# A change to a kernel

A Trainium2 kernel in raw Bass. Each change is traced through the code before it is run; then its result is given, and at the end why.

## The inputs

The reference program's inputs, by name, type and shape:

~~~text
x: float32 [8, 256, 128]
ctx_1024: float32 [8, 256, 128]
L0_attn_w_qkv: float32 [384, 128]
L0_attn_b_qkv: float32 [384]
L0_attn_w_out: float32 [128, 128]
L0_attn_b_out: float32 [128]
L0_xattn_gamma_x: float32 [128]
L0_xattn_beta_x: float32 [128]
L0_xattn_gamma_l: float32 [128]
L0_xattn_beta_l: float32 [128]
L0_xattn_Wq: float32 [128, 512]
L0_xattn_Wkv: float32 [128, 1024]
L0_xattn_Wo: float32 [512, 128]
L0_ffn_router_w: float32 [8, 128]
L0_ffn_W1: float32 [8, 128, 512]
L0_ffn_b1: float32 [8, 512]
L0_ffn_W2: float32 [8, 512, 128]
L0_ffn_b2: float32 [8, 128]
~~~

## The kernel

This version passes the check below. Parts that the changes do not touch are left out, as marked.

~~~python
import math
from contextlib import ExitStack
import numpy as np
import concourse.bass as bass
from concourse import mybir
ALU = mybir.AluOpType
ACT = mybir.ActivationFunctionType
AX = mybir.AxisListType.X
F32 = mybir.dt.float32
F16 = mybir.dt.float16
BF16 = mybir.dt.bfloat16
I32 = mybir.dt.int32
P = 128
NB, S, D = 8, 256, 128
NT = NB * S // P
NH, DH = 16, 8
XH, XD = 8, 64
INNER = XH * XD
KC = 2 * S // P
NE, FF = 8, 512
FC = FF // P
# ... lines 22 to 29 left out
def shape_constants():
    c = np.zeros((P, C_END), np.float32)
    c[:, C_ID:C_ID + P] = np.eye(P)
    half = XD // 2
# ... lines 34 to 45 left out
class Step:
    def __init__(self, t=None, r=None):
        self.t = t
        if r is None:
            self.f, self.a, self.b, self.c = t + 1, t, t - 1, t - 2
            self.F, self.A, self.B, self.C = (0 <= n < NB for n in (t + 1, t, t - 1, t - 2))
        else:
            self.f, self.a, self.b, self.c = r + 3, r + 2, r + 1, r
            self.F = self.A = self.B = self.C = True
            self.t = None
# ... lines 56 to 67 stand in the diff
        u += ["oT", "att"] * self.A + ["pT3", "o2T0", "o2T1", "xo"] * self.B
        return u
    def use(self, name):
        here = self.uses()
        at = here.index(name)
        bank = at % 2
        local = at // 2
        def rises(t):
            n = len(Step(t).uses())
            return (n + 1 - bank) // 2
        if self.t is not None:
            return bank, sum(rises(t) for t in range(-1, self.t)) + local
        before = sum(rises(t) for t in range(-1, 2))
        return bank, self.r * rises(2) + (before + local)
def each_step(engine, body):
    for t in (-1, 0, 1):
        body(Step(t))
    with engine.Fori(0, 5) as r:
        body(Step(r=r))
    for t in (7, 8, 9):
        body(Step(t))
def wait(engine, sem, value):
    if not isinstance(value, int) or value > 0:
        engine.wait_ge(sem, value)
def build(nc, x, ctx_in, wqkv, bqkv, wout, bout, gam, wq, wk, wks, wv, wo, wr, w1, b1, w2, b2, cst, sel, out):
    ctx = ExitStack()
    with ctx:
        def sb(name, shape, dt=F32):
            return ctx.enter_context(nc.sbuf_tensor(name, shape, dt))
        def pb(name, shape, dt=F32):
            return ctx.enter_context(nc.psum_tensor(name, shape, dt))
        def sem(name):
            return ctx.enter_context(nc.semaphore(name))
        xs = sb("xs", [P, NT, D])
        cx = sb("cx", [P, NT, D])
        vall = sb("vall", [P, NT, D])
        y3 = vall
        yT = cx[:, :, :].rearrange("p t d -> p (t d)")
# ... lines 106 to 110 left out
        gam_s = sb("gam_s", [P, 4])
        wq_s = sb("wq_s", [P, INNER])
        wk_s = sb("wk_s", [P, INNER])
        wks_s = sb("wks_s", [P, INNER])
        wv_s = sb("wv_s", [P, INNER])
# ... lines 116 to 132 left out
        mv2 = sb("mv2", [P, 4, 2])
        var4 = sb("var4", [P, 4])
        lv4 = sb("lv4", [P, 4])
        rs4 = sb("rs4", [P, 4])
        xn = sb("xn", [P, 2, D])
        xnT = sb("xnT", [P, S])
        qk = sb("qk", [P, 2, 2 * D])
        ss = sb("ss", [P, 2, 2, NH])
        l2 = sb("l2", [P, 2, 2, NH])
        qn = sb("qn", [P, 2, 2, D])
        sq = qn[:, :, :, :].rearrange("p k c d -> p k (c d)")
# ... lines 144 to 146 left out
        X = sb("X", [P, NH, 2, S])
        L = sb("L", [P, NH, 2, S])
        ncol = sb("ncol", [P, NH, 2])
        rcol = sb("rcol", [P, NH, 2])
        vp = sb("vp", [P, NH, 2, DH + 2])
        aoT = sb("aoT", [P, 4, S])
        den = sb("den", [P, 2, NH])
        rden = sb("rden", [P, 2, NH])
        o = sb("o", [P, 2, D])
        oT = sb("oT", [P, S])
        cn = sb("cn", [P, 2, D])
        cT = sb("cT", [P, S])
# ... lines 159 to 172 stand in the diff
        mT = sb("mT", [XH, S], BF16)
        E = sb("E", [P, 2, KC, S])
        sel_f = E[:, :, :, :].rearrange("p a b c -> p (a b c)")[0:XH, 0:XH * P]
        rpv = sb("rpv", [P, 2, 4])
        oh = sb("oh", [XD + 1, 4, S])
        o2 = sb("o2", [P, 2, INNER])
        o2T = sb("o2T", [P, 4, S])
        yn = sb("yn", [P, 2, D])
        yTs = sb("yTs", [P, S])
        Xf = X[:, :, :, :].rearrange("p a b c -> p (a b c)")
        w1_s = Xf[:, 0:NE * FF].rearrange("p (e f) -> p e f", e=NE)
        w2_s = Xf[:, NE * FF:2 * NE * FF].rearrange("p (e c d) -> p e c d", e=NE, c=FC)
# ... lines 185 to 188 left out
        G = Lf[:, 2 * NT * P:4 * NT * P].bitcast(BF16).rearrange("p (r q) -> p r q", r=4)
        o2f = o2[:, :, :].rearrange("p a b -> p (a b)")
        probs, tmp8, hot = (o2f[:, n * NT * NE:(n + 1) * NT * NE].rearrange("p (t e) -> p t e", t=NT) for n in range(3))
        hotb = o2f[:, 768:768 + NT * NE // 2].bitcast(BF16).rearrange("p (t e) -> p t e", t=NT)
        dest = o2f[:, 832:832 + NT].bitcast(I32)
        r16 = o2f[:, 848:848 + 6 * NT].rearrange("p (n t) -> p n t", n=6)
        eqd = o2f[:, 512:512 + 2 * P].rearrange("p (r q) -> p r q", r=2)
        zero = aoT[:, :, :].rearrange("p g q -> p (g q)")[:, 0:CAP]
# ... lines 197 to 204 stand in the diff
        psW = pb("psW", [P, 2, 512])
        psC = pb("psC", [P, 2, 512])
        psS = pb("psS", [P, KC, S])
        psA = pb("psA", [P, 512])
        psP = pb("psP", [P, 512])
        psAg = psA[:, :].rearrange("p (g q) -> p g q", g=2)
        psPh = psP[:, :].rearrange("p (h q) -> p h q", h=2)
        ring = [psC[:, 0, :], psC[:, 1, :], psS[:, 0:2, :].rearrange("p a b -> p (a b)"),
                psS[:, 2:4, :].rearrange("p a b -> p (a b)")]
        psR = psA[:, 0:NT * NE].rearrange("p (t e) -> p t e", t=NT)
        x_loaded, ctx_loaded, attn_w_loaded = sem("x_loaded"), sem("ctx_loaded"), sem("attn_w_loaded")
        xattn_w_loaded, exp_b_loaded, exp_w_loaded = sem("xattn_w_loaded"), sem("exp_b_loaded"), sem("exp_w_loaded")
        dve_consts = sem("dve_consts")
        x_var_ready, x_rs_ready = sem("x_var_ready"), sem("x_rs_ready")
        work_filled = [sem(f"work_filled{n}") for n in range(2)]
        work_read = [sem(f"work_read{n}") for n in range(2)]
        xn_ready, ss_ready, l2_ready, stack_ready = sem("xn_ready"), sem("ss_ready"), sem("l2_ready"), sem("stack_ready")
        cos_done, clip_done, ln_done, diff_done = sem("cos_done"), sem("clip_done"), sem("ln_done"), sem("diff_done")
        act_chain, kern_done, vp_ready, av_done = sem("act_chain"), sem("kern_done"), sem("vp_ready"), sem("av_done")
        ao_stored, o_ready, oh_stored = sem("ao_stored"), sem("o_ready"), sem("oh_stored")
# ... lines 225 to 231 stand in the diff
        zeroed, scattered = sem("zeroed"), sem("scattered")
        xin_loaded = [sem(f"xin_loaded{n}") for n in range(4)]
        xinT_filled, xinT_ready = sem("xinT_filled"), sem("xinT_ready")
        h_filled, h_stored, y_filled, y_stored = sem("h_filled"), sem("h_stored"), sem("y_filled"), sem("y_stored")
        gathered, final_ready, out_done = sem("gathered"), sem("final_ready"), sem("out_done")
        y_saved = [sem(f"y_saved{n}") for n in range(2)]
        block = ctx.enter_context(nc.Block())
        def W(s, name):
            bank, n = s.use(name)
            return bank, n, psW[:, bank, :]
        blocks = [(0, blk) for blk in range(4)] + [(e, 0) for e in range(1, NE)]
        def store_hidden(eng, m, first):
# ... lines 244 to 247 left out
            for c in range(first, FC, 2):
                eng.wait_ge(h_filled, FC * m + c + 1)
                dst, src, bias = hT[m % 2][:, c, 0:width], ring[c][:, 0:width], b1_s[:, e, c:c + 1]
                if first == 0:
                    eng.activation(dst, src, ACT.Relu, bias=bias).then_inc(h_even, 1)
                else:
                    eng.tensor_scalar(dst, src, bias, 0.0, ALU.add, ALU.max).then_inc(h_odd, 1)
        h_even, h_odd = sem("h_even"), sem("h_odd")
        ybank = [psP[:, :], psW[:, 1, :]]
        @block.sync
        def _(sp):
            sp.dma_start(xs[:, :, :], x.rearrange("(t p) d -> p t d", p=P)).then_inc(x_loaded, 16)
            for dst, src in ((cst_s, cst), (wqkv_s, wqkv), (bqkv_s, bqkv), (wout_s, wout), (bout_s, bout)):
                sp.dma_start(dst[:, :], src).then_inc(attn_w_loaded, 16)
            sp.dma_start(cx[:, :, :], ctx_in.rearrange("(t p) d -> p t d", p=P)).then_inc(ctx_loaded, 16)
            for dst, src in ((gam_s, gam), (wk_s, wk), (wks_s, wks), (wv_s, wv), (wq_s, wq), (sel_f, sel), (wr_s, wr)):
                sp.dma_start(dst if dst is sel_f else dst[:, :], src).then_inc(xattn_w_loaded, 16)
            sp.dma_start(wo_s[:, :, :], wo.rearrange("(c p) d -> p c d", p=P)).then_inc(xattn_w_loaded, 16)
            sp.dma_start(b1_s[:, :, :], b1.rearrange("p (e c) -> p e c", e=NE)).then_inc(exp_b_loaded, 16)
            sp.dma_start(b2_s[:, :], b2).then_inc(exp_b_loaded, 16)
            sp.wait_ge(dve_consts, 1)
# ... lines 269 to 290 stand in the diff
                if e > 4:
                    sp.wait_ge(xinT_filled, e - 4)
                row = (e - 1) * CAP
                sp.dma_start(xin[:, r, 0:2, :], x_slots[row:row + 2 * P, :].rearrange("(c p) d -> p c d", p=P))\
                  .then_inc(xin_loaded[r], 16)
                sp.dma_start(xin[0:CAP - 2 * P, r, 2, :], x_slots[row + 2 * P:row + CAP, :]).then_inc(xin_loaded[r], 16)
            for e in range(1, NE):
                r = e % 2
                sp.wait_ge(y_stored, 4 + e)
# ... lines 300 to 302 left out
                sp.dma_start(y_slots[row + 2 * P:row + CAP, :], yo[0:CAP - 2 * P, r, 2, :]).then_inc(y_saved[r], 16)
            out_v = out.rearrange("(t p) d -> p t d", p=P)
            for n in range(4):
                sp.wait_ge(final_ready, n + 1)
                sp.dma_start(out_v[:, 4 * n:4 * n + 4, :], xs[:, 4 * n:4 * n + 4, :]).then_inc(out_done, 16)
            sp.wait_ge(out_done, 64)
            for r in range(2):
                sp.wait_ge(y_saved[r], 32 * len(range(r or 2, NE, 2)))
            sp.wait_ge(zeroed, 16 * 7)
# ... lines 312 to 323 stand in the diff
            for t in range(NT):
                pool.indirect_dma_start(x_slots, bass.IndirectOffsetOnAxis(ap=dest[:, t:t + 1], axis=0),
                                        y3[:, t, :], None, bounds_check=SLOTS - 1, oob_is_err=False)\
                    .then_inc(scattered, 16)
            for r in range(2):
                pool.wait_ge(y_saved[r], 32 * len(range(r or 2, NE, 2)))
            pool.wait_ge(y_stored, 4)
            for t in range(NT):
                pool.indirect_dma_start(res[:, t, :], None, y_slots,
                                        bass.IndirectOffsetOnAxis(ap=dest[:, t:t + 1], axis=0),
                                        bounds_check=SLOTS - 1, oob_is_err=False).then_inc(gathered, 16)
        @block.scalar
        def _(act):
# ... lines 337 to 341 left out
            def head(s, h):
                act.wait_ge(scores_done, s.b * XH + h + 1)
                wait(act, pv_done, s.b * XH + h - 1)
                act.activation(E[:, h % 2, :, :], psS[:, :, :], ACT.Exp).then_inc(exps_done, 1)
            def store_head(s, h):
                act.wait_ge(pv_done, s.b * XH + h + 1)
                if h >= 4:
                    bank, u, _ = W(s, f"pT{h // 2 - 2}")
                    act.wait_ge(work_filled[bank], u + 1)
                act.activation(oh[:, h % 4, :], psPh[0:XD + 1, h % 2, :], ACT.Copy).then_inc(oh_stored, 1)
            def inv_std(c, var, rs, value):
                act.wait_ge(var, value)
                act.activation(lv4[:, c:c + 2], var4[:, c:c + 2], ACT.Ln)
# ... lines 355 to 367 stand in the diff
                        act.wait_ge(clip_done, s.a * 8 + 2 * g + 2)
                        act.activation(L[:, hs, :, :], X[:, hs, :, :], ACT.Ln, bias=1.0)
                        act.activation(X[:, hs, :, :], X[:, hs, :, :], ACT.Ln, bias=1.0, scale=-1.0)\
# ... lines 371 to 387 stand in the diff
                        act.wait_ge(diff_done, s.a * 4 + g + 1)
                        xg = X[:, 4 * g:4 * g + 4, :, :]
                        act.activation(xg, xg, ACT.Tanh, scale=0.25).then_inc(act_chain, 1)
                    for g in range(4):
                        act.wait_ge(act_chain, s.a * 12 + g + 1)
                        xg = X[:, 4 * g:4 * g + 4, :, :]
# ... lines 394 to 399 left out
                def kernel_value(g):
                    act.wait_ge(act_chain, s.a * 12 + 8 + g + 1)
                    xg = X[:, 4 * g:4 * g + 4, :, :]
                    act.activation(xg, xg, ACT.Exp, scale=DECAY).then_inc(kern_done, 1)
# ... lines 404 to 427 left out
        def norm_pair(dve, dst, src, mean, rs, done):
            for c in range(2):
                last = dve.tensor_scalar(dst(c), src(c), mean(c), rs(c), ALU.subtract, ALU.mult)
            last.then_inc(done, 1)
        @block.vector
        def _(dve):
            dve.memset(zero[:, :], 0.0).then_inc(dve_consts, 1)
# ... lines 435 to 450 left out
            dve.tensor_scalar(lnvar[:, :], mv[:, :, 1], LN_EPS, None, ALU.add).then_inc(x_var_ready, 1)
# ... lines 452 to 455 left out
            dve.tensor_copy(sel_s[:, :], sel_f).then_inc(dve_consts, 1)
            dve.wait_ge(x_rs_ready, 1)
            def flat(ap):
                return ap.rearrange("p a b -> p (a b)")
            def body(s):
                def filled(name):
# ... lines 462 to 467 stand in the diff
                              lambda c: lnrs[:, bass.ds(2 * s.f + c, 1)], xn_ready)
                if s.B:
# ... lines 470 to 475 stand in the diff
                if s.B:
# ... lines 477 to 548 stand in the diff
                if s.F:
                    dve.wait_ge(l2_ready, s.f + 1)
                    for kind in range(2):
                        dve.tensor_tensor(
                            qn[:, kind, :, :].rearrange("p c (h d) -> p c h d", h=NH),
                            qk[:, :, kind * D:kind * D + D].rearrange("p c (h d) -> p c h d", h=NH),
                            l2[:, :, kind, :].rearrange("p c (h a) -> p c h a", a=1).to_broadcast([P, 2, NH, DH]), ALU.mult)
                    dve.drain()
                    def twice(ap):
                        return ap.rearrange("p g (a d) -> p g a d", a=1).to_broadcast([P, 2 * NH, 2, DH])
                    for kind in range(2):
                        unit = qn[:, kind, :, :].rearrange("p c (h d) -> p (c h) d", h=NH)
                        high = stack[:, kind, :, 0:3:2, :] if kind == 0 else stack[:, kind, :, 0:2, :]
                        dve.tensor_copy(high, twice(unit))
                    dve.drain()
                    for kind in range(2):
                        unit = qn[:, kind, :, :].rearrange("p c (h d) -> p (c h) d", h=NH)
                        low = stack[:, kind, :, 1:4:2, :] if kind == 0 else stack[:, kind, :, 2:4, :]
                        last = dve.tensor_tensor(low, twice(unit), twice(stack[:, kind, :, 0, :]), ALU.subtract)
                    last.then_inc(stack_ready, 1)
                if s.B:
                    for n in range(2 * XH):
                        read, w = filled(f"mx{n}")
                        dve.tensor_reduce(out=mx[:, n % 2, n // 2:n // 2 + 1], in_=w, op=ALU.max, axis=AX).then_inc(read, 1)
                    dve.drain()
                    dve.tensor_scalar(negm[:, :, :], mx[:, :, :], -1.0, None, ALU.mult).then_inc(negm_ready, 1)
                if s.F:
                    for name, dst in (("qS", qT), ("kS", kT)):
                        read, w = filled(name)
                        dve.tensor_copy(dst[:, :, :].rearrange("p a b -> p (a b)"), w.bitcast(F16)).then_inc(read, 1)
                if s.B:
                    read, w = filled("mT")
                    dve.tensor_copy(mT[:, :], w[0:XH, :].bitcast(BF16)[:, 0:S]).then_inc(read, 1)
                def norm_heads(n):
                    read, w = filled(f"pT{n}")
                    heads = w[:, 0:4 * (XD + 1)].rearrange("p (h q d) -> p h q d", h=2, q=2)
                    dve.reciprocal(rpv[:, n % 2, :].rearrange("p (h q) -> p h q", h=2), heads[:, :, :, XD])
                    dve.drain()
                    dst = o2[:, :, 2 * n * XD:(2 * n + 2) * XD].rearrange("p q (h d) -> p h q d", h=2)
                    dve.tensor_tensor(dst, heads[:, :, :, 0:XD],
                                      rpv[:, n % 2, :].rearrange("p (h q a) -> p h q a", h=2, a=1).to_broadcast([P, 2, 2, XD]),
                                      ALU.mult).then_inc(read, 1)
                def statistics(c, sources, scale, shift, ready):
                    dve.drain()
                    for n, src in enumerate(sources):
                        dve.bn_stats(st2[:, c + n, :], src)
                    dve.drain()
                    for n in range(2):
# ... lines 597 to 616 stand in the diff
                            dve.wait_ge(cos_done, s.f * 8 + 2 * g + pair + 1)
                            dve.tensor_scalar(X[:, 4 * g + 2 * pair:4 * g + 2 * pair + 2, :, :].rearrange("p a b c -> p (a b c)"),
# ... lines 619 to 629 stand in the diff
                    norm_heads(1)
                if s.A:
                    aos = []
                    for q in range(2):
                        read, w = filled(f"ao{q}")
                        aos.append((read, w.rearrange("p (h d) -> p h d", h=NH)))
                        dve.tensor_scalar(den[:, q, :], aos[q][1][:, :, DH + 1], 1e-12, None, ALU.mult)
                    dve.drain()
                    for q in range(2):
                        dve.tensor_tensor(den[:, q, :], den[:, q, :], aos[q][1][:, :, DH], ALU.max)
# ... lines 640 to 642 left out
                    for q in range(2):
                        dve.tensor_tensor(o[:, q, :].rearrange("p (h d) -> p h d", h=NH), aos[q][1][:, :, 0:DH],
                                          rden[:, q, :].rearrange("p (h a) -> p h a", a=1).to_broadcast([P, NH, DH]),
                                          ALU.mult).then_inc(aos[q][0], 1)
# ... lines 647 to 649 left out
                if s.A:
                    read, w = filled("oT")
                    dve.tensor_copy(oT[:, :], w[:, 0:S]).then_inc(read, 1)
                    read, w = filled("att")
                    xa = xs[:, bass.ds(2 * s.a, 2), :]
                    dve.tensor_tensor(xa, xa,
                                      w[:, 0:S].rearrange("p (c d) -> p c d", c=2), ALU.add).then_inc(read, 1)
                    statistics(0, [flat(xs[:, bass.ds(2 * s.a + c, 1), :]) for c in range(2)],
                               1.0 + LN_EPS, LN_EPS * LN_EPS, x1_var_ready)
                if s.B:
                    norm_heads(3)
                    for n in range(2):
                        read, w = filled(f"o2T{n}")
                        dve.tensor_copy(o2T[:, 2 * n:2 * n + 2, :].rearrange("p a b -> p (a b)"), w).then_inc(read, 1)
                    read, w = filled("xo")
                    xo_t = xs[:, bass.ds(2 * s.b, 2), :]
                    dve.tensor_tensor(xo_t, xo_t, w[:, 0:S].rearrange("p (c d) -> p c d", c=2), ALU.add).then_inc(read, 1)
# ... lines 667 to 734 left out
            def store_inputs(m):
                e = blocks[m][0]
                dve.wait_ge(xinT_filled, e)
                if e > 2:
                    dve.wait_ge(h_filled, FC * (m - 1))
# ... lines 740 to 761 left out
            for n in range(4):
                dve.wait_ge(gathered, 16 * NT) if n == 0 else None
                dve.tensor_tensor(xs[:, 4 * n:4 * n + 4, :], xs[:, 4 * n:4 * n + 4, :],
                                  res[:, 4 * n:4 * n + 4, :], ALU.add).then_inc(final_ready, 1)
        @block.tensor
        def _(pe):
            pe.wait_ge(attn_w_loaded, 80)
            pe.wait_ge(dve_consts, 2)
            def body(s):
                def fill(name):
                    bank, u, w = W(s, name)
                    wait(pe, work_read[bank], u)
                    return work_filled[bank], w
                def stored(name):
                    bank, u, _ = W(s, name)
                    pe.wait_ge(work_read[bank], u + 1)
                def turn(name, src, ready, value):
                    pe.wait_ge(ready, value)
                    full, w = fill(name)
# ... lines 781 to 790 stand in the diff
                        if c == 0:
                            stored("xnT")
# ... lines 793 to 798 stand in the diff
                            stored("ctxT")
# ... lines 800 to 826 stand in the diff
                        mm = pe.matmul(w[:, c * NE:(c + 1) * NE], yTs[:, c * P:(c + 1) * P], wr_s[:, :],
# ... lines 828 to 838 stand in the diff
                        full, w = fill(name)
                        wv_ = w.bitcast(F16).rearrange("p (g c t) -> p g c t", g=4, c=2)
                        for g in range(4):
                            for c in range(2):
                                src = stack[:, kind, c * NH + 4 * g:c * NH + 4 * g + 4, :, :].rearrange("p h s d -> p (h s d)")
                                mm = pe.transpose(wv_[:, g, c, :], src, id16[:, :])
                        mm.then_inc(full, 1)
                if s.B:
                    pe.wait_ge(negm_ready, s.b + 1)
                    full, w = fill("mT")
                    for c in range(2):
                        mm = pe.transpose(w[0:XH, :].bitcast(BF16)[:, c * P:(c + 1) * P], negm[:, c, :], idb[:, :])
                    mm.then_inc(full, 1)
                def scores(h):
# ... lines 853 to 863 stand in the diff
                    pe.wait_ge(exps_done, s.b * XH + h + 1)
                    wait(pe, oh_stored, s.b * XH + h)
                    for c in range(KC):
                        mm = pe.matmul(psPh[0:XD + 1, h % 2, :], V[:, c, h, :], E[:, h % 2, c, :],
                                       start=(c == 0), stop=(c == KC - 1))
                    mm.then_inc(pv_done, 1)
                def attention(g):
                    pe.wait_ge(vp_ready, s.a * 4 + g + 1)
                    wait(pe, ao_stored, s.a * 4 + g - 1)
                    for c in range(2):
                        for j in range(4):
                            h = 4 * g + j
                            mm = pe.matmul(psAg[32 * j:32 * j + DH + 2, g % 2, :], vp[:, h, c, :], X[:, h, c, :],
                                           start=(c == 0), stop=(c == 1), tile_position=(0, 32 * j))
                    mm.then_inc(av_done, 1)
                def cosines(g, pair):
                    if g == 0 and pair == 0:
                        stored("kS")
                    wait(pe, clip_done, s.f * 8 + 2 * g + pair)
                    for c in range(2):
                        for m in range(2):
                            j = 2 * pair + m
                            rows = slice(32 * j, 32 * j + 32)
                            mm = pe.matmul(psC[:, m, c * S:(c + 1) * S], kT[rows, g, c * P:(c + 1) * P], qT[rows, g, :],
# ... lines 888 to 894 stand in the diff
                    full, w = fill(f"pT{n}")
                    for m in range(2):
                        for q in range(2):
                            at = (2 * m + q) * (XD + 1)
                            mm = pe.transpose(w[:, at:at + XD + 1], oh[:, (2 * n + m) % 4, q * P:(q + 1) * P],
                                              ident[0:XD + 1, 0:XD + 1])
                    mm.then_inc(full, 1)
                for g in range(4):
                    if s.A:
# ... lines 904 to 916 left out
                if s.A:
                    pe.wait_ge(ao_stored, s.a * 4 + 4)
                    for q in range(2):
                        full, w = fill(f"ao{q}")
                        for g in range(4):
                            mm = pe.transpose(w[:, g * P:(g + 1) * P], aoT[:, g, q * P:(q + 1) * P], ident)
                        mm.then_inc(full, 1)
# ... lines 924 to 1075 left out
~~~

## The check

Each version is built for the chip and then run in the instruction-level simulator with its race detector on. The run must end, and the outputs must be finite and agree with the reference within bounds. A version can fail by a data race, a semaphore race, a deadlock, NaN or inf, wrong values, a read of memory that it has not written, or a refusal by the build. The simulator fills memory that was never written with NaN and refuses most reads of bytes that still belong to an earlier tile.

## Change 1, to the kernel above

~~~diff
--- before.py
+++ after.py
@@ -56,12 +56,9 @@
             self.r = r
     def uses(self):
         u = []
-        u += ["xnT"] * self.F + ["ctxT"] * self.B
-        u += [f"qkv{c}" for c in range(2)] * self.F
-        u += [f"kx{n}" for n in range(4)] * self.B + [f"v{n}" for n in range(2)] * self.B
-        u += ["yT"] * self.C + ["latT"] * self.B
-        u += ["v2", "v3", "q0", "q1", "kl0", "kl1"] * self.B
-        u += ["logits"] * self.C
+        u += ["latT"] * self.B + ["xnT"] * self.F + ["ctxT", "q0", "q1"] * self.B
+        u += ["qkv0", "qkv1"] * self.F + ["kl0", "kl1", "kx0", "kx1", "kx2", "kx3"] * self.B
+        u += ["yT", "logits"] * self.C
         u += [f"mx{n}" for n in range(2 * XH)] * self.B
         u += ["qS", "kS"] * self.F + ["mT"] * self.B
         u += ["pT0", "pT1"] * self.B + ["ao0", "ao1"] * self.A + ["pT2"] * self.B
@@ -159,14 +156,10 @@
         ln = sb("ln", [P, 2, D])
         lT = sb("lT", [P, S])
         kcs = sb("kcs", [P, 4, 2, S])
-        k1 = sb("k1", [P, 4, 2 * S], F16)
-        k2 = sb("k2", [P, 4, 2 * S], F16)
-        q1 = sb("q1", [P, 4, S], F16)
-        q2 = sb("q2", [P, 4, S], F16)
-        KS = sb("KS", [P, XH, 2 * S], F16)
-        QQ = sb("QQ", [P, 2, XH, S], F16)
-        Q1 = QQ[:, 0]
-        Q2 = QQ[:, 1]
+        kf = sb("kf", [P, 4, 2 * S])
+        qf = sb("qf", [P, 4, S])
+        kb = sb("kb", [P, 4, 2 * S], BF16)
+        qb = sb("qb", [P, 4, S], BF16)
         V = sb("V", [P, KC, XH, XD + 1])
         mx = sb("mx", [P, 2, XH])
         negm = sb("negm", [P, 2, XH], BF16)
@@ -197,8 +190,7 @@
         zb = sb("zb", [P, P], BF16)
         xin = E[:, :, :, :].rearrange("p a b c -> p (a b c)")[:, 0:4 * 3 * D].rearrange("p (r c d) -> p r c d", r=4, c=3)
         xinT = kcs[:, :, :, :].rearrange("p a b c -> p (a b c)")[:, 0:2 * CAP].rearrange("p (r s) -> p r s", r=2)
-        hT = [KS[:, :, :].rearrange("p a b -> p (a b)").bitcast(F32).rearrange("p (c s) -> p c s", c=FC),
-              QQ[:, :, :, :].rearrange("p k a b -> p (k a b)").bitcast(F32).rearrange("p (c s) -> p c s", c=FC)]
+        hT = [kf, sb("hT1", [P, FC, 2 * S])]
         yo = o2T[:, :, :].rearrange("p a b -> p (a b)")[:, 0:2 * 3 * D].rearrange("p (r c d) -> p r c d", r=2, c=3)
         x_slots = nc.dram_tensor("x_slots", (SLOTS, D), F32, kind="Internal").ap()
         y_slots = nc.dram_tensor("y_slots", (SLOTS, D), F32, kind="Internal").ap()
@@ -225,7 +217,8 @@
         x1_var_ready, x1_rs_ready = sem("x1_var_ready"), sem("x1_rs_ready")
         x2_var_ready, x2_rs_ready = sem("x2_var_ready"), sem("x2_rs_ready")
         cn_ready, ln_ready, yn_ready = sem("cn_ready"), sem("ln_ready"), sem("yn_ready")
-        split_ready, stacked = sem("split_ready"), sem("stacked")
+        qf_ready, kl_ready, kx_ready, kqb_ready = sem("qf_ready"), sem("kl_ready"), sem("kx_ready"), sem("kqb_ready")
+        v_filled, v_stored = sem("v_filled"), sem("v_stored")
         negm_ready, scores_done, exps_done, pv_done = sem("negm_ready"), sem("scores_done"), sem("exps_done"), sem("pv_done")
         lg_sub, lg_exp, pbc_ready, prow_filled, prow_ready = sem("lg_sub"), sem("lg_exp"), sem("pbc_ready"), sem("prow_filled"), sem("prow_ready")
         g_ready, g_used, rank_done, dest_ready = sem("g_ready"), sem("g_used"), sem("rank_done"), sem("dest_ready")
@@ -269,22 +262,9 @@
             for n in range(NE - 1):
                 rows = x_slots[n * CAP:(n + 1) * CAP, :].rearrange("a d -> (a d)").rearrange("(p f) -> p f", p=P)
                 sp.dma_start(rows, zero[:, :]).then_inc(zeroed, 16)
-            def body(s):
-                if s.t == 8:
-                    sp.wait_ge(av_done, 4 * NB)
-                    sp.dma_start(w1_s, w1.rearrange("e p f -> p e f")).then_inc(exp_w_loaded, 16)
-                    sp.dma_start(w2_s, w2.rearrange("e (c p) d -> p e c d", p=P)).then_inc(exp_w_loaded, 16)
-                if not s.B:
-                    return
-                sp.wait_ge(split_ready, s.b + 1)
-                wait(sp, scores_done, s.b * XH)
-                for dst, low, high in ((KS[:, :, :], k1, k2), (Q1, q1, q1), (Q2, q2, q2)):
-                    heads = dst.rearrange("p (c two) n -> p two c n", two=2)
-                    for two in range(2):
-                        for half, src in ((0, low), (1, high)):
-                            sp.dma_start(heads[64 * half:64 * half + 64, two], src[64 * two:64 * two + 64, :, :])\
-                              .then_inc(stacked, 16)
-            each_step(sp, body)
+            sp.wait_ge(av_done, 4 * NB)
+            sp.dma_start(w1_s, w1.rearrange("e p f -> p e f")).then_inc(exp_w_loaded, 16)
+            sp.dma_start(w2_s, w2.rearrange("e (c p) d -> p e c d", p=P)).then_inc(exp_w_loaded, 16)
             sp.wait_ge(scattered, 16 * NT)
             for e in range(1, NE):
                 r = (e - 1) % 4
@@ -312,12 +292,22 @@
         @block.gpsimd
         def _(pool):
             def body(s):
-                if not s.A:
-                    return
+                def round_heads(dst, src, ready):
+                    pool.wait_ge(ready, s.b + 1)
+                    pool.drain()
+                    pool.tensor_scalar(dst, src, 1.0, None, ALU.mult).then_inc(kqb_ready, 1)
                 for g in range(4):
-                    pool.wait_ge(ln_done, s.a * 4 + g + 1)
-                    pool.tensor_tensor(X[:, 4 * g:4 * g + 4, :, :], X[:, 4 * g:4 * g + 4, :, :],
-                                       L[:, 4 * g:4 * g + 4, :, :], ALU.subtract).then_inc(diff_done, 1)
+                    if s.A:
+                        pool.wait_ge(ln_done, s.a * 4 + g + 1)
+                        pool.tensor_tensor(X[:, 4 * g:4 * g + 4, :, :], X[:, 4 * g:4 * g + 4, :, :],
+                                           L[:, 4 * g:4 * g + 4, :, :], ALU.subtract).then_inc(diff_done, 1)
+                    if s.B and g == 0:
+                        round_heads(qb[:, :, :], qf[:, :, :], qf_ready)
+                        round_heads(kb[:, :, S:2 * S], kf[:, :, S:2 * S], kl_ready)
+                    if s.B and g == 1:
+                        pool.wait_ge(kx_ready, s.b + 1)
+                        pool.tensor_tensor(kf[:, :, 0:S], kcs[:, :, 0, :], kcs[:, :, 1, :], ALU.add)
+                        round_heads(kb[:, :, 0:S], kf[:, :, 0:S], kx_ready)
             each_step(pool, body)
             pool.wait_ge(dest_ready, 1)
             pool.wait_ge(zeroed, 16 * 7)
@@ -355,13 +345,13 @@
                 act.drain()
                 act.activation(rs4[:, c:c + 2], lv4[:, c:c + 2], ACT.Exp, scale=-0.5).then_inc(rs, 1)
             def body(s):
-                def value_tile(n):
-                    bank, u, w = W(s, f"v{n}")
+                def value_tiles(n):
                     if n == 0:
                         wait(act, pv_done, s.b * XH)
-                    act.wait_ge(work_filled[bank], u + 1)
-                    act.activation(V[:, n, :, 0:XD], w.rearrange("p (h d) -> p h d", h=XH), ACT.Copy)\
-                       .then_inc(work_read[bank], 1)
+                    act.wait_ge(v_filled, 2 * s.b + n + 1)
+                    act.activation(V[:, 2 - 2 * n:4 - 2 * n, :, 0:XD],
+                                   psS[:, :, :].rearrange("p (t c) (h d) -> p t (c h) d", t=2, d=XD), ACT.Copy)\
+                       .then_inc(v_stored, 1)
                 for g in range(4):
                     if s.A:
                         hs = slice(4 * g, 4 * g + 4)
@@ -371,17 +361,13 @@
                            .then_inc(ln_done, 1)
                     if g == 0 and s.C:
                         inv_std(2, x2_var_ready, x2_rs_ready, s.c + 1)
-                    if g == 1 and s.B:
-                        value_tile(0)
-                        value_tile(1)
+                    if g < 2 and s.B:
+                        value_tiles(g)
                     if g == 1 and s.F:
                         act.wait_ge(ss_ready, s.f + 1)
                         act.activation(l2[:, :, :, :], ss[:, :, :, :], ACT.Ln)
                         act.drain()
                         act.activation(l2[:, :, :, :], l2[:, :, :, :], ACT.Exp, scale=-0.5).then_inc(l2_ready, 1)
-                    if g == 2 and s.B:
-                        value_tile(2)
-                        value_tile(3)
                 if s.A:
                     act.preload_act_table_set(TA_TABLE)
                     for g in range(4):
@@ -462,6 +448,10 @@
                     bank, u, w = W(s, name)
                     dve.wait_ge(work_filled[bank], u + 1)
                     return work_read[bank], w
+                if s.B:
+                    dve.wait_ge(x1_rs_ready, s.b + 1)
+                    norm_pair(dve, lambda c: ln[:, c, :], lambda c: flat(xs[:, bass.ds(2 * s.b + c, 1), :]),
+                              lambda c: mv2[:, c, 0:1], lambda c: rs4[:, c:c + 1], ln_ready)
                 if s.F:
                     norm_pair(dve, lambda c: xn[:, c, :], lambda c: flat(xs[:, bass.ds(2 * s.f + c, 1), :]),
                               lambda c: flat(mv[:, bass.ds(2 * s.f + c, 1), 0:1]),
@@ -470,6 +460,9 @@
                     norm_pair(dve, lambda c: cn[:, c, :], lambda c: flat(cx[:, bass.ds(2 * s.b + c, 1), :]),
                               lambda c: flat(mv[:, bass.ds(NT + 2 * s.b + c, 1), 0:1]),
                               lambda c: lnrs[:, bass.ds(NT + 2 * s.b + c, 1)], cn_ready)
+                    read, w = filled("latT")
+                    dve.tensor_scalar(lT[:, :], w[:, 0:S], gam_s[:, 2:3], gam_s[:, 3:4], ALU.mult, ALU.add)\
+                       .then_inc(read, 1)
                 if s.F:
                     read, w = filled("xnT")
                     dve.tensor_copy(xnT[:, :], w[:, 0:S]).then_inc(read, 1)
@@ -477,72 +470,45 @@
                     read, w = filled("ctxT")
                     dve.tensor_scalar(cT[:, :], w[:, 0:S], gam_s[:, 0:1], gam_s[:, 1:2], ALU.mult, ALU.add)\
                        .then_inc(read, 1)
+                    for n in range(2):
+                        read, w = filled(f"q{n}")
+                        dve.tensor_scalar(qf[:, 2 * n:2 * n + 2, :].rearrange("p a b -> p (a b)"), w,
+                                          XD ** -0.5, None, ALU.mult).then_inc(read, 1)
+                    dve.drain().then_inc(qf_ready, 1)
                 if s.F:
                     for c in range(2):
                         read, w = filled(f"qkv{c}")
                         dve.tensor_tensor(qk[:, c, :], w[:, 0:2 * D], bqkv_s[:, 0:2 * D], ALU.add)
                         dve.tensor_tensor(flat(vall[:, bass.ds(2 * s.f + c, 1), :]), w[:, 2 * D:3 * D],
                                           bqkv_s[:, 2 * D:3 * D], ALU.add).then_inc(read, 1)
-                    dve.drain()
-                    dve.tensor_tensor(sq[:, :, :], qk[:, :, :], qk[:, :, :], ALU.mult)
-                    dve.drain()
-                    dve.tensor_reduce(out=ss[:, :, :, :].rearrange("p c k h -> p (c k h)"),
-                                      in_=sq[:, :, :].rearrange("p c (g d) -> p (c g) d", d=DH), op=ALU.add, axis=AX)
-                    dve.drain()
-                    dve.tensor_scalar(ss[:, :, :, :], ss[:, :, :, :], 1e-24, None, ALU.max).then_inc(ss_ready, 1)
-                if s.B:
+                if s.B:
+                    for n in range(2):
+                        read, w = filled(f"kl{n}")
+                        dve.tensor_copy(kf[:, 2 * n:2 * n + 2, S:2 * S], w.rearrange("p (a b) -> p a b", a=2))\
+                           .then_inc(read, 1)
+                    dve.drain().then_inc(kl_ready, 1)
                     for n in range(4):
                         read, w = filled(f"kx{n}")
                         dve.tensor_tensor(kcs[:, n, :, :].rearrange("p a b -> p (a b)"), w, rope, ALU.mult)\
                            .then_inc(read, 1)
+                    dve.drain().then_inc(kx_ready, 1)
+                if s.F:
+                    dve.drain()
+                    dve.tensor_tensor(sq, qk[:, :, :], qk[:, :, :], ALU.mult)
+                    dve.drain()
+                    dve.tensor_reduce(out=ss[:, :, :, :].rearrange("p c k h -> p (c k h)"),
+                                      in_=sq.rearrange("p c (g d) -> p (c g) d", d=DH), op=ALU.add, axis=AX)
+                    dve.drain()
+                    dve.tensor_scalar(ss[:, :, :, :], ss[:, :, :, :], 1e-24, None, ALU.max).then_inc(ss_ready, 1)
                 if s.C:
                     dve.wait_ge(x2_rs_ready, s.c + 1)
-                    for c in range(2):
-                        dve.tensor_scalar(yn[:, c, :], flat(xs[:, bass.ds(2 * s.c + c, 1), :]), mv2[:, 2 + c, 0:1],
-                                          rs4[:, 2 + c:3 + c], ALU.subtract, ALU.mult)
-                    last = dve.tensor_scalar(flat(y3[:, bass.ds(2 * s.c, 1), :]), flat(xs[:, bass.ds(2 * s.c, 1), :]),
-                                             mv2[:, 2, 0:1], rs4[:, 2:3], ALU.subtract, ALU.mult)
-                    last.then_inc(yn_ready, 1)
-                    dve.tensor_scalar(flat(y3[:, bass.ds(2 * s.c + 1, 1), :]), flat(xs[:, bass.ds(2 * s.c + 1, 1), :]),
-                                      mv2[:, 3, 0:1], rs4[:, 3:4], ALU.subtract, ALU.mult)
-                if s.B:
-                    dve.wait_ge(x1_rs_ready, s.b + 1)
-                    norm_pair(dve, lambda c: ln[:, c, :], lambda c: flat(xs[:, bass.ds(2 * s.b + c, 1), :]),
-                              lambda c: mv2[:, c, 0:1], lambda c: rs4[:, c:c + 1], ln_ready)
-                if s.B:
-                    dve.drain()
-                    dve.tensor_tensor(kcs[:, :, 0, :], kcs[:, :, 0, :], kcs[:, :, 1, :], ALU.add)
-                    wait(dve, stacked, s.b * 192)
-                if s.C:
+                    norm_pair(dve, lambda c: yn[:, c, :], lambda c: flat(xs[:, bass.ds(2 * s.c + c, 1), :]),
+                              lambda c: mv2[:, 2 + c, 0:1], lambda c: rs4[:, 2 + c:3 + c], yn_ready)
+                    dve.drain()
+                    dve.tensor_copy(y3[:, bass.ds(2 * s.c, 2), :], yn[:, :, :])
                     read, w = filled("yT")
-                    dve.tensor_copy(yT[:, bass.ds(s.c * S, S)], w[:, 0:S])
-                    dve.tensor_copy(yTs[:, :], w[:, 0:S]).then_inc(read, 1)
-                if s.B:
-                    read, w = filled("latT")
-                    dve.tensor_scalar(lT[:, :], w[:, 0:S], gam_s[:, 2:3], gam_s[:, 3:4], ALU.mult, ALU.add)\
-                       .then_inc(read, 1)
-                    dve.drain()
-                    dve.tensor_copy(k1[:, :, 0:S], kcs[:, :, 0, :])
-                    dve.drain()
-                    dve.tensor_tensor(k2[:, :, 0:S], kcs[:, :, 0, :], k1[:, :, 0:S], ALU.subtract)
-                    qs = [filled(f"q{n}") for n in range(2)]
-                    for n, (read, w) in enumerate(qs):
-                        dve.tensor_scalar(q1[:, 2 * n:2 * n + 2, :].rearrange("p a b -> p (a b)"), w,
-                                          XD ** -0.5, None, ALU.mult)
-                    dve.drain()
-                    for n, (read, w) in enumerate(qs):
-                        dve.scalar_tensor_tensor(q2[:, 2 * n:2 * n + 2, :].rearrange("p a b -> p (a b)"), w,
-                                                 XD ** -0.5, q1[:, 2 * n:2 * n + 2, :].rearrange("p a b -> p (a b)"),
-                                                 ALU.mult, ALU.subtract).then_inc(read, 1)
-                    ks = [filled(f"kl{n}") for n in range(2)]
-                    for n, (read, w) in enumerate(ks):
-                        dve.tensor_copy(k1[:, 2 * n:2 * n + 2, S:2 * S], w.rearrange("p (a b) -> p a b", a=2))
-                    dve.drain()
-                    for n, (read, w) in enumerate(ks):
-                        dve.tensor_tensor(k2[:, 2 * n:2 * n + 2, S:2 * S], w.rearrange("p (a b) -> p a b", a=2),
-                                          k1[:, 2 * n:2 * n + 2, S:2 * S], ALU.subtract).then_inc(read, 1)
-                    dve.drain().then_inc(split_ready, 1)
-                if s.C:
+                    dve.tensor_copy(yTs[:, :], w[:, 0:S])
+                    dve.tensor_copy(yT[:, bass.ds(s.c * S, S)], w[:, 0:S]).then_inc(read, 1)
                     read, w = filled("logits")
                     dve.tensor_copy(lgs[:, bass.ds(2 * s.c, 2), :], w[:, 0:2 * NE].rearrange("p (c e) -> p c e", c=2))\
                        .then_inc(read, 1)
@@ -597,20 +563,29 @@
                         dve.bn_aggr(mv2[:, c + n, :], st2[:, c + n, :])
                     dve.drain()
                     dve.tensor_scalar(var4[:, c:c + 2], mv2[:, c:c + 2, 1], scale, shift, ALU.mult, ALU.add).then_inc(ready, 1)
+                def values_over_sums(g):
+                    hs = slice(4 * g, 4 * g + 4)
+                    dve.wait_ge(kern_done, s.a * 4 + g + 1)
+                    dve.tensor_reduce(out=ncol[:, hs, :], in_=X[:, hs, :, :], op=ALU.add, axis=AX)
+                    dve.drain()
+                    dve.reciprocal(rcol[:, hs, :], ncol[:, hs, :])
+                    dve.drain()
+                    for c in range(2):
+                        dve.tensor_tensor(vp[:, hs, c, 0:DH],
+                                          vall[:, bass.ds(2 * s.a + c, 1), 32 * g:32 * g + 32]
+                                          .rearrange("p a (h d) -> p (a h) d", h=4),
+                                          rcol[:, hs, c:c + 1].to_broadcast([P, 4, DH]), ALU.mult)
+                    dve.tensor_copy(vp[:, hs, :, DH], rcol[:, hs, :]).then_inc(vp_ready, 1)
+                if s.A:
+                    values_over_sums(0)
                 for g in range(4):
-                    hs = slice(4 * g, 4 * g + 4)
                     if s.A:
-                        dve.wait_ge(kern_done, s.a * 4 + g + 1)
-                        dve.tensor_reduce(out=ncol[:, hs, :], in_=X[:, hs, :, :], op=ALU.add, axis=AX)
-                        dve.drain()
-                        dve.reciprocal(rcol[:, hs, :], ncol[:, hs, :])
-                        dve.drain()
-                        for c in range(2):
-                            dve.tensor_tensor(vp[:, hs, c, 0:DH],
-                                              vall[:, bass.ds(2 * s.a + c, 1), 32 * g:32 * g + 32]
-                                              .rearrange("p a (h d) -> p (a h) d", h=4),
-                                              rcol[:, hs, c:c + 1].to_broadcast([P, 4, DH]), ALU.mult)
-                        dve.tensor_copy(vp[:, hs, :, DH], rcol[:, hs, :]).then_inc(vp_ready, 1)
+                        if g < 3:
+                            values_over_sums(g + 1)
+                        if s.t == 0 and g == 0:
+                            dve.wait_ge(zeroed, 16 * 7)
+                        dve.wait_ge(av_done, s.a * 4 + g + 1)
+                        dve.tensor_copy(aoT[:, g, :], psAg[:, g % 2, :]).then_inc(ao_stored, 1)
                     if s.F:
                         wait(dve, av_done, s.f * 4 + g - 3)
                         for pair in range(2):
@@ -619,11 +594,6 @@
                                               psC[:, :, :].rearrange("p a b -> p (a b)"),
                                               float(np.float32(-1.0 + CLIP)), float(np.float32(1.0 - CLIP)),
                                               ALU.max, ALU.min).then_inc(clip_done, 1)
-                    if s.A:
-                        if s.t == 0 and g == 0:
-                            dve.wait_ge(zeroed, 16 * 7)
-                        dve.wait_ge(av_done, s.a * 4 + g + 1)
-                        dve.tensor_copy(aoT[:, g, :], psAg[:, g % 2, :]).then_inc(ao_stored, 1)
                     if s.B and g == 2:
                         norm_heads(0)
                 if s.B:
@@ -781,10 +751,32 @@
                     for c in range(2):
                         mm = pe.transpose(w[:, c * P:(c + 1) * P], src[:, c, :], ident)
                     mm.then_inc(full, 1)
+                def values(n, src):
+                    if n == 0:
+                        wait(pe, exps_done, s.b * XH)
+                    else:
+                        pe.wait_ge(v_stored, 2 * s.b + 1)
+                    for c in range(2):
+                        mm = pe.matmul(psS[:, 2 * c:2 * c + 2, :].rearrange("p a b -> p (a b)"),
+                                       src[:, c * P:(c + 1) * P], wv_s[:, :], start=True, stop=True)
+                    mm.then_inc(v_filled, 1)
+                if s.B:
+                    turn("latT", ln, ln_ready, s.b + 1)
                 if s.F:
                     turn("xnT", xn, xn_ready, s.f + 1)
                 if s.B:
                     turn("ctxT", cn, cn_ready, s.b + 1)
+                def keys_or_queries(name, weights):
+                    for n in range(2):
+                        full, w = fill(f"{name}{n}")
+                        for m in range(2):
+                            c = 2 * n + m
+                            mm = pe.matmul(w[:, m * S:(m + 1) * S], weights[:, c * P:(c + 1) * P], lT[:, :],
+                                           start=True, stop=True)
+                        mm.then_inc(full, 1)
+                if s.B:
+                    stored("latT")
+                    keys_or_queries("q", wq_s)
                 if s.F:
                     for c in range(2):
                         full, w = fill(f"qkv{c}")
@@ -793,6 +785,8 @@
                         pe.matmul(w[:, 0:3 * D], xnT[:, c * P:(c + 1) * P], wqkv_s[:, :], start=True, stop=True)\
                           .then_inc(full, 1)
                 if s.B:
+                    keys_or_queries("kl", wk_s)
+                    values(0, lT)
                     for n in range(4):
                         full, w = fill(f"kx{n}")
                         if n == 0:
@@ -800,27 +794,8 @@
                         pe.matmul(w[:, 0:S], wk_s[:, n * P:(n + 1) * P], cT[:, :], start=True, stop=True)
                         pe.matmul(w[:, S:2 * S], wks_s[:, n * P:(n + 1) * P], cT[:, :], start=True, stop=True)\
                           .then_inc(full, 1)
-                    for n in range(2):
-                        full, w = fill(f"v{n}")
-                        pe.matmul(w, cT[:, n * P:(n + 1) * P], wv_s[:, :], start=True, stop=True).then_inc(full, 1)
                 if s.C:
                     turn("yT", yn, yn_ready, s.c + 1)
-                if s.B:
-                    turn("latT", ln, ln_ready, s.b + 1)
-                    for n in range(2):
-                        full, w = fill(f"v{2 + n}")
-                        if n == 0:
-                            stored("latT")
-                        pe.matmul(w, lT[:, n * P:(n + 1) * P], wv_s[:, :], start=True, stop=True).then_inc(full, 1)
-                    for name, weights in (("q", wq_s), ("kl", wk_s)):
-                        for n in range(2):
-                            full, w = fill(f"{name}{n}")
-                            for m in range(2):
-                                c = 2 * n + m
-                                mm = pe.matmul(w[:, m * S:(m + 1) * S], weights[:, c * P:(c + 1) * P], lT[:, :],
-                                               start=True, stop=True)
-                            mm.then_inc(full, 1)
-                if s.C:
                     full, w = fill("logits")
                     stored("yT")
                     for c in range(2):
@@ -828,11 +803,15 @@
                                        start=True, stop=True)
                     mm.then_inc(full, 1)
                 if s.B:
-                    pe.wait_ge(stacked, (s.b + 1) * 192)
+                    values(1, cT)
+                if s.B:
+                    pe.wait_ge(kqb_ready, 3 * s.b + 3)
                     for n in range(2 * XH):
                         h, c = n // 2, n % 2
+                        rows = slice(XD * (h % 2), XD * (h % 2) + XD)
                         full, w = fill(f"mx{n}")
-                        pe.matmul(w, Q1[:, h, c * P:(c + 1) * P], KS[:, h, :], start=True, stop=True).then_inc(full, 1)
+                        pe.matmul(w, qb[rows, h // 2, c * P:(c + 1) * P], kb[rows, h // 2, :], start=True, stop=True)\
+                          .then_inc(full, 1)
                 if s.F:
                     pe.wait_ge(stack_ready, s.f + 1)
                     for kind, name in enumerate(("qS", "kS")):
@@ -853,11 +832,10 @@
                     wait(pe, exps_done, s.b * XH + h)
                     if h == 0:
                         stored("mT")
+                    rows = slice(XD * (h % 2), XD * (h % 2) + XD)
                     for c in range(KC):
                         dst = psS[:, c, :]
-                        keys = KS[:, h, c * P:(c + 1) * P]
-                        pe.matmul(dst, keys, Q1[:, h, :], start=True, stop=False)
-                        pe.matmul(dst, keys, Q2[:, h, :], start=False, stop=False)
+                        pe.matmul(dst, kf[rows, h // 2, c * P:(c + 1) * P], qf[rows, h // 2, :], start=True, stop=False)
                         mm = pe.matmul(dst, sel_s[:, h * P:(h + 1) * P], mT[:, :], start=False, stop=True)
                     mm.then_inc(scores_done, 1)
                 def weighted(h):
@@ -888,7 +866,7 @@
                                            start=True, stop=True)
                     mm.then_inc(cos_done, 1)
                 if s.B:
-                    stored("v3")
+                    pe.wait_ge(v_stored, 2 * s.b + 2)
                     scores(0)
                 def turn_heads(n):
                     pe.wait_ge(oh_stored, s.b * XH + 2 * n + 2)
~~~

### Trace

**Step 1. The hunks in order.**
- `uses()`: reordered; `v0..v3` leave the work-bank list.
- Buffers: `k1,k2,q1,q2,KS,QQ` go; `kf,qf` (F32) and `kb,qb` (BF16) come. `hT` becomes `[kf, hT1]`.
- Semaphores: `split_ready, stacked` go; `qf_ready, kl_ready, kx_ready, kqb_ready, v_filled, v_stored` come.
- Sync: per-step stacking DMAs go; the expert weight loads remain.
- Pool: rounding into `qb`/`kb` and the `kcs` sum are added.
- ACT: `value_tiles` reads `psS` into `V`.
- DVE: `ln` norm first, q/kl/kx stores reordered, `ss` later, `y3` copied from `yn`, `values_over_sums` one group ahead, `aoT` copy before the clips.
- PE: same order as `uses()`; `values` into `psS`; `mx` and `scores` take 64-row slices.

**Step 2. Do the work-bank orders agree?** Middle step, all flags on: latT at 0 (bank 0), xnT 1, ctxT 2, q0 3, q1 4, qkv0 5, qkv1 6, kl0 7, kl1 8, kx0..3 at 9..12, yT 13, logits 14, mx0 at 15. PE fills latT, xnT, ctxT, q0, q1, qkv0, qkv1, kl0, kl1, kx0..3, yT, logits, mx. DVE reads in that order. At t=-1 only xnT, qkv0, qkv1, qS, kS exist, in the same order on both sides. `rises` is computed from the same list, and the loop uses `Step(2)`, so values continue. ACT no longer increments `work_read` for the values, and no entry remains for them. The counts agree.

**Step 3. Space and shapes.** Removed: 4096+4096+2048+2048+8192+8192 = 28672 bytes. Added: 8192+4096+4096+2048+8192 = 26624. SBUF use shrinks. `hT[m % 2][:, c, 0:width]` indexes [P,4,512] in both entries, as before. `kf` is reused by experts only after PE fills `h_filled`, behind the last scores.

**Step 4. Values through `psS`.** PE `values(0, lT)` waits `exps_done` 8b; b=0 has no wait and no earlier reader. Each c writes 512 floats, one bank. ACT waits `v_filled` 2b+1 and `pv_done` 8b, then writes `V[:, 2:4]`, the latent tiles. PE `values(1, cT)` waits `v_stored` 2b+1; ACT writes `V[:, 0:2]`. `scores(0)` waits `v_stored` 2b+2, replacing `stored("v3")`. For b=7 the values are 56, 15, 15, 16. The input view has c stride 256 and h stride 64, so `(c h)` is one stride of 64 over 8 heads; output and input are both [P,2,8,64]. Is `lT` ready? `stored("latT")` precedes the queries, and `stored("ctxT")` in kx0 precedes `values(1)`. These accesses are ordered.

**Step 5. Pool's new inputs.** DVE writes `qf`, then `dve.drain().then_inc(qf_ready, 1)`; likewise `kl_ready`, `kx_ready`. Pool waits b+1 for each. The sum `kf[:, :, 0:S]` is followed by `pool.drain()` inside `round_heads`, and each core keeps to its own partitions anyway. `kqb_ready` rises three per step; PE waits 3b+3, hence 3 at b=0, 12 at b=3, 24 at b=7. That covers the unincremented sum too. For overwrites: DVE's next `qf`, `kf`, `kcs` writes wait for a PE fill issued after the previous step's `kqb_ready` wait and scores; Pool's next `qb`/`kb` writes wait for `qf_ready`/`kl_ready` behind those fills. All operands are in SBUF, so Pool may take them.

**Step 6. Do the starts of the bodies block each other?** DVE first waits `x1_rs_ready` b+1, whose variance DVE produced in the preceding step; the ACT call that answers it is in left-out lines, but it is not in the printed opening of ACT's body. ACT g=0: logarithms on old clips, `inv_std(2)`, `value_tiles(0)`. PE reaches `values(0)` needing only DVE stores that wait for nothing further from ACT. DVE's `x2_rs_ready` is served before `value_tiles(0)`. ACT g=1 logs, then `value_tiles(1)` needs logits filled, which needs yT, which DVE reaches after `ss_ready`. Pool g=1 waits `ln_done` 4a+2, issued ahead of `value_tiles(1)`. No cycle here.

**Step 7. The moved `aoT` copy and look-ahead.** Does waiting `av_done` 4a+g+1 before the clips add a dependency? The clips already wait `s.f * 4 + g - 3`; with f=a+1 this is 4a+g+1, the same number. The new part is `values_over_sums(g + 1)` waiting `kern_done` 4a+g+2 ahead of clip g. ACT's calls of `kernel_value` are left out. If they stood behind heads whose scores follow `cosines(g,1)`, a cycle would arise; the printed lines do not show that. At g=3 nothing is added. `vp` slices are distinct per group, and the previous step's attention was awaited by the `aoT` copies.

**Step 8. The remaining DVE moves.** `norm_pair` into `yn`, drain, then `y3` copy: tiles 2c, 2c+1 of `vall`, while attention reads tiles 2a. `yTs` is copied before `yT`, whose completion carries the increment; as with `norm_pair`, the later instruction of the same FIFO queue signals. `sq` depends on `qk`, with `dve.drain()` between. `sq.rearrange` works on the access pattern already formed.

**Step 9. Arithmetic.** Query column chunk c holds heads 2c and 2c+1, so `rows = 64*(h%2)` with `h // 2` is the right head. BF16 maxima serve only as a shift through `mT`, which cancels in the softmax denominator from `V`'s extra column. The true scores are F32. `XD ** -0.5` is applied once, in `qf`.

**Step 10. Row tiles and banks.** The odd-head scores use rows 64:128, while `sel_s`/`mT` use rows 0:8, both into `psS[:, c, :]`. The Trainium skill's PSUM page warns that different row tiles must not access one bank at once, measured for tiles of one tiling mode. Here the 64-row matmul and the 8-row one are of different tile sizes, and the Trainium skill does not say whether such a pair overlaps. In `mx`, consecutive users of a bank, mx1 and mx3 for instance, are separated by `work_read`. So `mx` closes, but `scores` stays an open hazard. Even heads share row group 0 and do not raise it. The accumulation itself is sound: `start=True` at c=1 clears only a finished group's bits.

**Step 11. Sync removal.** `av_done` 32 still precedes the `w1_s`/`w2_s` loads over `X`. No remaining printed line waits `stacked` or `split_ready`.

**Step 12. Weighing.** No certain fault appears. Ranked risks: a bank conflict in odd-head `scores`, then a cycle through the unseen `kernel_value` order. The riskiest new access is Pool's write of `kf[:, :, 0:S]` read by PE, closed by `pe.wait_ge(kqb_ready, 3 * s.b + 3)`. The forecast is a pass.

Verdict before the run: it passes the check (chance of passing: 73 in 100).

### Result

The version failed with a data race.

~~~text
PsumBankConflict: PSUM bank conflict (core 0): PE WRITE(psA) and the earlier DVE READ(psA) both use PSUM bank 6, partitions 0-31, and nothing orders them: the earlier instruction is DVE instruction #916 and engine PE is only synchronized with DVE instructions through #915.
Prior Instruction I-1988 : DVE TensorCopy wait:S[av_done]>=29 out=[dt.float32@aoT_set:[[1024, 128], [1, 256]]] in=[dt.float32@psA_set:[[512, 128], [1, 256]]]  update:S[ao_stored]++1
Current Instruction I-3671 :  PE Matmult wait:S[ao_stored]>=28 out=[dt.float32@psA_set+256:[[512, 10], [1, 256]]] in=[dt.float32@X_set+2048:[[8192, 128], [1, 256]], dt.float32@vp_set+80:[[320, 128], [1, 10]]] start_tensor_calc=True stop_tensor_calc=False tile_size=(128, 32) tile_position=(0, 0) 
~~~

## Why change 1 failed

Another version passed the same check. Against the failing version:

~~~diff
--- before.py
+++ after.py
@@ -293,8 +293,8 @@
         def _(pool):
             def body(s):
                 def round_heads(dst, src, ready):
+                    pool.wait_ge(dve_consts, 1)
                     pool.wait_ge(ready, s.b + 1)
-                    pool.drain()
                     pool.tensor_scalar(dst, src, 1.0, None, ALU.mult).then_inc(kqb_ready, 1)
                 for g in range(4):
                     if s.A:
@@ -307,7 +307,8 @@
                     if s.B and g == 1:
                         pool.wait_ge(kx_ready, s.b + 1)
                         pool.tensor_tensor(kf[:, :, 0:S], kcs[:, :, 0, :], kcs[:, :, 1, :], ALU.add)
-                        round_heads(kb[:, :, 0:S], kf[:, :, 0:S], kx_ready)
+                        pool.drain()
+                        pool.tensor_scalar(kb[:, :, 0:S], kf[:, :, 0:S], 1.0, None, ALU.mult).then_inc(kqb_ready, 1)
             each_step(pool, body)
             pool.wait_ge(dest_ready, 1)
             pool.wait_ge(zeroed, 16 * 7)
@@ -847,7 +848,7 @@
                     mm.then_inc(pv_done, 1)
                 def attention(g):
                     pe.wait_ge(vp_ready, s.a * 4 + g + 1)
-                    wait(pe, ao_stored, s.a * 4 + g - 1)
+                    wait(pe, ao_stored, s.a * 4 + g)
                     for c in range(2):
                         for j in range(4):
                             h = 4 * g + j
~~~

`psA` is one bank: `psAg` splits its 512 floats into two 256-float halves, so groups g and g-1 share it. The Matmult writes `psA_set+256` with `ao_stored>=28`: `s.a * 4 + g - 1` at a=7, g=1. The copy waits `av_done>=29`, so it reads group 0's half. It is the 29th `ao_stored`, and a wait for 28 does not cover it.

That wait was always too small by one, but DVE order hid it. Before the change, the `aoT` copy of group g-1 preceded the `tensor_copy` that increments `vp_ready` for group g. The change puts `values_over_sums(g + 1)` ahead of the copy. PE's `vp_ready` wait of 30 then reaches only the instruction before the copy, likely #915 against #916.

In steps with F on, `cosines` waits for `clip_done`, and those clips now follow the copy; that likely covered a below 7. At t=7, F is off.

The repair's `wait(pe, ao_stored, s.a * 4 + g)` demands 29 and cures the ordering. The rule, from the message and the Trainium skill's page "PSUM — Partial Sum Buffer", is that two engines must not be in one bank and quadrant together, even at different columns. On a chip an overlap raises `PSUM_COLLISION` and can spoil the read (not run).

The trace in hindsight. Step 7 went wrong. It examined the moved copy for new waits and possible cycles, then closed with "`vp` slices are distinct per group, and the previous step's attention was awaited by the `aoT` copies". It never asked what the old position of the copy had guaranteed to PE, nor read `psA` as one bank.

The printed lines were enough: `psA = pb("psA", [P, 512])`, the `g % 2` halves, and `wait(pe, ao_stored, s.a * 4 + g - 1)`. For a=7, g=1 that is 28, while the copy of group 0 gives 29, and `values_over_sums(1)` releases `vp_ready` before it.

Step 12 therefore ranked the wrong risks. The row-tile hazard that step 10 left open in `scores` stands unchanged in the passing version. The simulator pass settles nothing about it on a chip. The counts rechecked in steps 3, 4 and 7, namely the space sums, the b=7 waits and the `av_done` equality, are right.

To carry over. When an increment is moved ahead of a PSUM read on the same engine, recheck each wait that the old order made sufficient, counting halves of one bank as one resource, and run the last step, where the interleaved work and its waits drop out.
